# A change to a kernel

A Trainium2 kernel in raw Bass. Each change is traced through the code before it is run; then its result is given, and at the end why.

## The inputs

From the reference program:

~~~python
kernel_name = 'mk_metaformer_d1_conv_nchw256_r2_ce81ca'
~~~

The reference program's inputs, by name, type and shape:

~~~text
x: float32 [4, 128, 32, 32]
L0_conv_offset_w: float32 [27, 128, 3, 3]
L0_conv_offset_b: float32 [27]
L0_conv_dcn_w: float32 [128, 128, 3, 3]
L0_ffn_W_gat: float32 [128, 16]
L0_ffn_att_src: float32 [4, 4]
L0_ffn_att_dst: float32 [4, 4]
L0_ffn_b_gat: float32 [16]
L0_ffn_ln_gamma: float32 [16]
L0_ffn_ln_beta: float32 [16]
L0_ffn_W1: float32 [4, 128, 256]
L0_ffn_b1: float32 [4, 256]
L0_ffn_W2: float32 [4, 256, 128]
L0_ffn_b2: float32 [4, 128]
L0_ffn_edge_index: int32 [2, 524288]
~~~

## The kernel

This version passes the check below. Parts that the changes do not touch are left out, as marked.

~~~python
from contextlib import ExitStack
import concourse.bass as bass
from concourse import mybir
P = 128
ALU = mybir.AluOpType
ACT = mybir.ActivationFunctionType
AX = mybir.AxisListType
F32 = mybir.dt.float32
BF16 = mybir.dt.bfloat16
I32 = mybir.dt.int32
RMAX = bass.bass_isa.ReduceOp.max
class Steps:
    def __init__(self, sem):
        self.sem, self.base, self.n = sem, 0, 0
    def now(self):
        return self.base + self.n
    def add(self, ins):
        ins.then_inc(self.sem, 1)
        self.n += 1
def metaformer(nc, x, offw, offb, dcnw, wgat, att_s, att_d, b_gat, ln_g, ln_b, w1, b1, w2, b2, edges, out,
               general_always=False):
    B, C, H, W = x.shape
    HW = H * W
    M = B * HW
    NT = M // P
    TB = HW // P
    K = 9
    NOFF = 3 * K
    HEADS, NE = att_s.shape
    HE = HEADS * NE
    HID = w1.shape[2]
    NF = HID // P
    EC = edges.shape[1] // P
    SHIFTS = [0, 1, W, W + 1]
    FRONT = W + 1
    EPS_C, EPS_T = 1e-6, 1e-5
    SEG = 256
    NSEG = EC // SEG
    CAP = 64
    PCAP = 16
    PICKED = 104
    OWN = 56
    REST = 96
    SUB = 10
    NSUB = NT // 4
    PC = SUB * NSUB
    ROW = HEADS + HEADS * (NE + 1)
    VAL = HEADS * (NE + 1)
    LO = 64
    assert PC == OWN + REST // 4 and CAP // 8 + 1 == K and EC % SEG == 0 and NSEG * 2 == NT and M == LO * LO and NE == 4
    with ExitStack() as ctx:
        def sb(name, shape, dt=F32):
            return ctx.enter_context(nc.sbuf_tensor(name, shape, dt))
        def sem(name):
            return ctx.enter_context(nc.semaphore(name))
        cells = nc.dram_tensor("cells", [FRONT + M, 4 * C], F32)
        src_rows = nc.dram_tensor("src_rows", [M, ROW], F32)
        dst_rows = nc.dram_tensor("dst_rows", [M, HEADS], F32)
# ... lines 59 to 62 left out
        PH, PW = H + 2, W + 2
        padded = sb("padded", [P, B * PH * PW])
        ringed = padded[:, :].rearrange("p (b y x) -> p b y x", b=B, y=PH)
        onehots = padded[:, 0:4096].bitcast(BF16).rearrange("p (h a j c) -> p h a j c", h=2, a=2, j=LO)
        late_at = [0]
        def late(shape):
            n = 1
            for d in shape[1:]:
                n *= d
            late_at[0] += n
            assert late_at[0] <= B * PH * PW
            flat = padded[:, late_at[0] - n:late_at[0]]
            if len(shape) == 3:
                return flat.rearrange("p (a b) -> p a b", b=shape[2])
            return flat.rearrange("p (a b c) -> p a b c", b=shape[2], c=shape[3])
        arena = sb("arena", [P, 2 * EC + 2 * K * 4 * C])
        edge_i = arena[:, 0:2 * EC].bitcast(I32).rearrange("p (s e) -> p s e", s=2)
        edge_f = edge_i
        cell = arena[:, 2 * EC:].rearrange("p (u k c f) -> p u k c f", u=2, k=K, c=4)
        y_exp = arena[:, 0:NT * NE * C].rearrange("p (i e c) -> p i e c", i=NT, e=NE)
        NSC, NST = 6912, 2 * K * C
        scratch = sb("scratch", [P, NSC])
        samp = scratch[:, NSC - NST:].rearrange("p (u k c) -> p u k c", u=2, k=K)
        ident = sb("ident", [P, P])
        last_row = sb("last_row", [P, P])
        fold = sb("fold", [P, 2, P])
        offw_sb = sb("offw_sb", [P, K, 32])
        dcnw_sb = sb("dcnw_sb", [P, K, C])
        PROJ = HE + 2 * HEADS
        wgat_sb = sb("wgat_sb", [P, PROJ])
        w1_sb = sb("w1_sb", [P, NE, HID])
        w2_sb = sb("w2_sb", [P, NE, NF, C])
        b1_sb = sb("b1_sb", [P, NE, NF])
        b2_sb = sb("b2_sb", [P, NE, C])
        offb_sb = sb("offb_sb", [P, NOFF])
        small = sb("small", [P, 5, HE])
        iota_i = arena[:, 2 * EC:2 * EC + P].bitcast(I32)
        att_products = arena[:, 2 * EC + P:2 * EC + P + HE]
        iota_f = sb("iota_f", [P, P])
        lanes = sb("lanes", [P, LO, CAP // 2], BF16)
        part_i = sb("part_i", [P, 4], I32)
        part_f = sb("part_f", [P, 4])
        zero_bf = sb("zero_bf", [P, 2 * LO], BF16)
        zero_f = sb("zero_f", [P, 320])
        pool_gate = sb("pool_gate", [P, 2])
        dve_gate = sb("dve_gate", [P, 64])
        stats = sb("stats", [P, NT, 6])
        st_a = sb("st_a", [P, 3, NT])
        mean = sb("mean", [P, NT])
        rstd = sb("rstd", [P, NT])
        shift = sb("shift", [P, NT])
        idx_i = sb("idx_i", [P, NT, K], I32)
        corner_w = sb("corner_w", [P, NT, 4, K])
        keys = sb("keys", [P, SEG])
        kept = sb("kept", [P, CAP + 8])
        kept_i = sb("kept_i", [P, 3, CAP], I32)
        kept_lohi = sb("kept_lohi", [P, 2, CAP], BF16)
        pairs1 = sb("pairs1", [P, NSEG * PCAP])
        pairs2 = sb("pairs2", [P, PICKED + 8])
        lost = sb("lost", [P, 2])
        pk_i = sb("pk_i", [P, 4, PC], I32)
        pk_src = sb("pk_src", [P, PC], I32)
        pk_row = sb("pk_row", [P, PC])
        pk_lo = sb("pk_lo", [P, PC])
        pk_hi = sb("pk_hi", [P, PC])
        pk_void = sb("pk_void", [P, PC])
        hist_sb = sb("hist_sb", [P, LO])
        count = sb("count", [P, NT])
        trow = late([P, NT, ROW])
# ... lines 132 to 147 left out
        NR = 4
# ... lines 149 to 153 left out
        sums = late([P, NT, VAL])
        dn = late([P, 6, NT, HEADS])
        score = late([P, NT, NE])
        gate = late([P, NT, NE])
        cmp = scratch[:, 6656:6912].rearrange("p (n i) -> p n i", n=8)
        general_i = sb("general_i", [P, 1], I32)
        GC = 8
        g_edge = sb("g_edge", [P, 2, GC], I32)
        g_int = sb("g_int", [P, 2, GC], I32)
        g_lohi = sb("g_lohi", [P, 2, GC])
        beta_mean = sb("beta_mean", [P, NE])
        act_gate = sb("act_gate", [P, 4])
        off_sb = scratch[:, 0:NT * NOFF].rearrange("p (t c) -> p t c", c=NOFF)
        TK = NT * K
        OROWS = 8
        NCH = H // OROWS
        col_sums = scratch[:, NSC - 2 * OROWS * W - NOFF:NSC - NOFF].rearrange("p (u f) -> p u f", u=2)
        add_taps = scratch[:, NSC - NOFF:NSC]
        (py, px, cy, cx, hy0, hy1, hx0, hx1, mask) = (
            scratch[:, NT * NOFF + n * TK:NT * NOFF + (n + 1) * TK].rearrange("p (t k) -> p t k", k=K) for n in range(9))
        (cy_i, cx_i, by_i, bx_i, bt_i) = (
            scratch[:, NT * NOFF + (9 + n) * TK:NT * NOFF + (10 + n) * TK].bitcast(I32).rearrange("p (t k) -> p t k", k=K)
            for n in range(5))
        bigf = arena[:, NT * NE * C:NT * NE * C + NT * VAL]
        big = bigf[:, :].rearrange("p (i h f) -> p i h f", h=HEADS, f=NE + 1)
        at = NT * NE * C + NT * VAL
        rest = arena[0:32, at:at + 4 * (PICKED - OWN)]
        rest_top = arena[0:32, at + 4 * (PICKED - OWN):at + 4 * (PICKED - OWN) + REST + 8]
        N_ENDS = sum((FRONT > shift) + (shift > 0) for shift in SHIFTS)
        POOL_CONST = 9
        HID_CREDIT = 2
        QUARTER = [range(SUB * e // NE, SUB * (e + 1) // NE) for e in range(NE)]
        banks = [ctx.enter_context(nc.psum_tensor(f"bank{n}", [P, 512], F32)) for n in range(8)]
        x_in = [sem(f"x_in{b}") for b in range(B)]
        w_in, offw_in = sem("w_in"), sem("offw_in")
        ident_ready, ring_ready, pad_ready, add_ready = (sem(n) for n in ("ident_ready", "ring_ready", "pad_ready",
                                                                          "add_ready"))
        cols_done, cols_copied = sem("cols_done"), sem("cols_copied")
        e_in = sem("e_in")
        pool_step = sem("pool_step")
        x_turned, x_copied = sem("x_turned"), sem("x_copied")
        var_ready, root_done = sem("var_ready"), sem("root_done")
        zeros_ready, ends_out = sem("zeros_ready"), sem("ends_out")
        general_known = sem("general_known")
        g_rows_in = [[sem(f"general_{n}_in{u}") for n in ("src", "dst")] for u in range(2)]
        (g_step, g_free, g_edges_in, g_idx, g_lg, g_ex, g_spread, g_used, g_sums, g_gate) = (
            sem("general_" + n) for n in ("step", "free", "edges_in", "idx", "lg", "ex", "spread", "used", "sums",
                                          "gate"))
        normed, n_turned, n_copied = sem("normed"), sem("n_turned"), sem("n_copied")
        cells_out = [sem(f"cells_out{b}") for b in range(B)]
        off_done, off_read, mask_done = sem("off_done"), sem("off_read"), sem("mask_done")
        dve = sem("dve")
        sampled = sem("sampled")
        cells_in = [sem(f"cells_in{s}") for s in range(6)]
        scaled_a, scaled_v, turned, samp_ready, conv_done, conv_read = (
            sem(n) for n in ("scaled_a", "scaled_v", "turned", "samp_ready", "conv_done", "conv_read"))
        hot_ready, hist_done = sem("hot_ready"), sem("hist_done")
        hist_copied = sem("hist_copied")
        t_normed, t_turned, t_copied = sem("t_normed"), sem("t_turned"), sem("t_copied")
        table_in = sem("table_in")
        shift_ready, t_normed_a, w_att_ready = sem("shift_ready"), sem("t_normed_a"), sem("w_att_ready")
        proj_done, rows_ready, rows_out = sem("proj_done"), sem("rows_ready"), sem("rows_out")
        amax_ready, amax_done, last_done = sem("amax_ready"), sem("amax_done"), sem("last_done")
# ... lines 217 to 229 left out
        PARAMS = [(offb_sb[:, :], offb.partition_broadcast(P)), (dcnw_sb[:, :, :], dcnw), (wgat_sb[:, 0:HE], wgat),
# ... lines 231 to 237 left out
        def _(sp):
# ... lines 239 to 274 left out
                with sp.Fori(0, EC // GC) as it:
                    sp.wait_ge(g_free, it + 1)
                    for s in range(2):
                        sp.dma_start(g_edge[:, s, :], edges[s].rearrange("(p e) -> p e", p=P)[:, bass.ds(it * GC, GC)])\
                            .then_inc(g_edges_in, 16)
            for g in range(NT // 4):
                sp.wait_ge(res_copied, g + 1)
                b, h = divmod(g, TB // 4)
                sp.dma_start(out[b].rearrange("c h w -> c (h w)")[:, h * 512:(h + 1) * 512],
                             chan[:, g * 512:(g + 1) * 512]).then_inc(res_out, 16)
            sp.wait_ge(res_out, 16 * (NT // 4))
        @block.gpsimd
        def _(pool):
            st = Steps(pool_step)
            st.add(nc.gpsimd.memset(ident[:, :], 0.0))
            pool.wait_ge(pool_step, st.now())
            nc.gpsimd.affine_select(out=ident[:, :], in_=ident[:, :], compare_op=ALU.not_equal, fill=1.0,
                                    base=0, pattern=[[-1, P]], channel_multiplier=1).then_inc(ident_ready, 1)
            nc.gpsimd.memset(ringed[:, :, ::PH - 1, :], 0.0)
            nc.gpsimd.memset(ringed[:, :, 1:PH - 1, ::PW - 1], 0.0).then_inc(ring_ready, 1)
            st.add(nc.gpsimd.memset(last_row[:, :], 1.0))
            pool.wait_ge(pool_step, st.now())
            st.add(nc.gpsimd.affine_select(out=last_row[:, :], in_=last_row[:, :], compare_op=ALU.is_ge, fill=0.0,
                                           base=-(P - 1), pattern=[[0, P]], channel_multiplier=1))
            st.add(nc.gpsimd.iota(iota_i[:, :], [[1, P]], base=0, channel_multiplier=0))
            st.add(nc.gpsimd.iota(part_i[:, 0:1], [[0, 1]], base=0, channel_multiplier=1))
            st.add(nc.gpsimd.iota(by_i, [[0, B], [P // W, TB], [1, 3], [0, 3]], base=-1, channel_multiplier=0))
            st.add(nc.gpsimd.iota(bx_i, [[0, NT], [0, 3], [1, 3]], base=-1, channel_multiplier=0))
            st.add(nc.gpsimd.iota(bt_i, [[HW, B], [0, TB], [0, K]], base=FRONT, channel_multiplier=0))
            st.add(nc.gpsimd.iota(lanes[:, :, :], [[1, LO], [0, CAP // 2]], base=0, channel_multiplier=0,
                                  allow_small_or_imprecise_dtypes=True))
            assert st.n == POOL_CONST, st.n
            for b in range(B):
                pool.wait_ge(cells_out[b], 64)
            pool.wait_ge(ends_out, 16 * N_ENDS)
            for t in range(NT):
                u = t % 2
                if t % TB == 0:
                    pool.wait_ge(sampled, t // TB + 1)
                for g in range(3):
                    if t >= 2:
                        pool.wait_ge(turned, 3 * (t - 2) + g + 1)
                    for k in range(3 * g, 3 * g + 3):
                        nc.gpsimd.indirect_dma_start(
                            cell[:, u, k, :, :].rearrange("p c f -> p (c f)"), None, cells[:, :],
                            bass.IndirectOffsetOnAxis(ap=idx_i[:, t, k:k + 1], axis=0))\
                            .then_inc(cells_in[3 * u + g], 16)
            pool.wait_ge(amax_ready, 1)
            nc.gpsimd.partition_all_reduce(amax[:, :], amax_p[:, :], P, RMAX).then_inc(amax_done, 1)
            pool.wait_ge(rows_out, 64)
            for p in range(NSUB):
                u = p % 2
                if p == 0:
                    pool.wait_ge(pair_idx_ready, 1)
                if p * SUB < OWN <= (p + 1) * SUB - 1:
                    pool.wait_ge(pair_idx_ready, 2)
                if p >= 2:
                    pool.wait_ge(pair_used, p - 1)
                for c in range(SUB):
                    j = p * SUB + c
                    nc.gpsimd.indirect_dma_start(
                        src_got[:, u, c, :], None, src_rows[:, :],
                        bass.IndirectOffsetOnAxis(ap=pk_src[:, j:j + 1], axis=0)).then_inc(pair_in[u], 16)
                    nc.gpsimd.indirect_dma_start(
                        dst_got[:, u, c, :], None, dst_rows[:, :],
                        bass.IndirectOffsetOnAxis(ap=pk_i[:, 2, j:j + 1], axis=0)).then_inc(pair_in[u], 16)
            pool.wait_ge(lost_ready, 1)
            nc.gpsimd.partition_all_reduce(lost_all[:, :], lost[:, 0:1], P, RMAX).then_inc(lost_done, 1)
            pool.wait_ge(general_known, 1)
            general = pool.value_load(general_i[0:1, 0:1], min_val=0, max_val=1)
            with pool.If(general == 1):
                nc.gpsimd.memset(pool_gate[:, 0:2], 0.0).then_inc(g_gate, 1)
                with pool.Fori(0, EC // GC // 2) as it:
                    for u in range(2):
                        pool.wait_ge(g_idx, 2 * it + u + 1)
                        pool.wait_ge(g_gate, 2 * it + u + 1)
                        nc.gpsimd.tensor_tensor(pool_gate[:, 0:1], ident[:, 0:1], ident[:, 1:2], ALU.add).then_inc(g_gate, 1)
                        for c in range(GC):
                            nc.gpsimd.indirect_dma_start(
                                src_got[:, 0, c, :], None, src_rows[:, :],
                                bass.IndirectOffsetOnAxis(ap=src_idx[:, 0, c:c + 1], axis=0)).then_inc(g_rows_in[u][0], 16)
                            nc.gpsimd.indirect_dma_start(
                                dst_got[:, 0, c, :], None, dst_rows[:, :],
                                bass.IndirectOffsetOnAxis(ap=dst_idx[:, 0, c:c + 1], axis=0)).then_inc(g_rows_in[u][1], 16)
            pool.wait_ge(gates_ready, 1)
            for g in range(NT // 4):
                if g == NT // 4 - 1:
                    pool.wait_ge(y_ready, NE * NSUB + 2)
                for t in range(4 * g, 4 * g + 2):
                    ins = nc.gpsimd.tensor_scalar(y_exp[:, t, 1, :], y_exp[:, t, 1, :], gate[:, t, 1:2], None, ALU.mult)
                ins.then_inc(second_weighed, 1)
        @block.tensor
        def _(pe):
# ... lines 368 to 378 left out
            def add_columns(m):
                pe.wait_ge(cols_copied, m + 1)
                b, j = divmod(m, NCH)
                for q in range(2):
                    o = (2 * j + q) * 32
                    mm = nc.tensor.matmul(banks[4 + b][:, o:o + NOFF], col_sums[0:96, m % 2, q * P:(q + 1) * P],
                                          add_taps[0:96, :], start=True, stop=True)
                mm.then_inc(off_done, 1)
            pe.wait_ge(offw_in, 16)
# ... lines 388 to 413 left out
            pe.wait_ge(off_read, B)
            hist = banks[7][:, 0:2 * LO]
            nc.tensor.matmul(hist, zero_bf[:, :], zero_bf[:, :], start=True, stop=False).then_inc(hist_done, 1)
            def turn(m):
                t, g = divmod(m, 3)
                pe.wait_ge(scaled_a, m + 1)
                pe.wait_ge(scaled_v, m + 1)
                for j in range(3):
                    for c in range(4):
                        mm = nc.tensor.matmul(banks[g][:, j * P:(j + 1) * P], cell[:, t % 2, 3 * g + j, c, :], ident[:, :],
                                              is_transpose=True, start=(c == 0), stop=(c == 3))
                mm.then_inc(turned, 1)
            def weigh(m):
                t, g = divmod(m, 3)
                pe.wait_ge(samp_ready, m + 1)
                if g == 0 and t >= 2:
                    pe.wait_ge(conv_read, t - 1)
                for k in range(3 * g, 3 * g + 3):
                    mm = nc.tensor.matmul(banks[3 + t % 2][:, 0:C], samp[:, t % 2, k, :], dcnw_sb[:, k, :],
                                          start=(k == 0), stop=(k == K - 1))
                if g == 2:
                    mm.then_inc(conv_done, 1)
            for m in range(3 * NT):
# ... lines 437 to 439 left out
                if m % 6 == 5:
                    pe.wait_ge(hot_ready, m // 6 + 1)
                    for c in range(CAP // 2):
                        both = [onehots[:, h, :, :, c].rearrange("p a j -> p (a j)") for h in range(2)]
                        mm = nc.tensor.matmul(hist, both[0], both[1], start=False, stop=False)
                    mm.then_inc(hist_done, 1)
            weigh(3 * NT - 1)
            nc.tensor.matmul(hist, zero_bf[:, :], zero_bf[:, :], start=False, stop=True).then_inc(hist_done, 1)
            pe.wait_ge(w_att_ready, 1)
            for g in range(NT // 4 + 1):
# ... lines 450 to 456 left out
                if g >= 1:
                    pe.wait_ge(t_copied, g)
                    for t in range(4 * g - 4, 4 * g):
                        i = t % (NT // 2)
                        mm = nc.tensor.matmul(banks[2 + t // (NT // 2)][:, i * PROJ:(i + 1) * PROJ],
                                              chan[:, t * P:(t + 1) * P], wgat_sb[:, :], start=True, stop=True)
                    if g % (NT // 8) == 0:
                        mm.then_inc(proj_done, 1)
# ... lines 465 to 468 left out
            pe.wait_ge(rows_ready, 2)
            nc.tensor.matmul(banks[6][:, 0:ROW], last_row[:, :], trow[:, NT - 1, :], start=True, stop=True)\
                .then_inc(last_done, 1)
            half = NT // 2 * VAL
            sum_bank = [banks[0][:, 0:half], banks[1][:, 0:half]]
            for h in range(2):
                pe.wait_ge(t_copied, NT // 4)
                mm = nc.tensor.matmul(sum_bank[h], zero_f[:, 0:P], zero_f[:, 0:half], start=True, stop=False)
            mm.then_inc(spread_used, NR)
            def up(s, e):
                chunk = chan[:, s * 512:(s + 1) * 512]
                for f in range(NF):
                    n = e * NF + f
                    pe.wait_ge(hid_ready, NE * NF * s + n + 1)
                    nc.tensor.matmul(banks[4 + n % 2][:, :], w1_sb[:, e, f * P:(f + 1) * P], chunk,
                                     start=True, stop=True).then_inc(up_done, 1)
            def down(s, e):
                pe.wait_ge(hid_ready, NE * NF * s + (e + 1) * NF + HID_CREDIT)
                pe.wait_ge(y_ready, NE * s + e + 1)
                for q in range(4):
                    for f in range(NF):
                        mm = nc.tensor.matmul(banks[6 + e % 2][:, q * C:(q + 1) * C],
                                              hid[:, (e % 2) * NF + f, q * P:(q + 1) * P], w2_sb[:, e, f, :],
                                              start=(f == 0), stop=(f == NF - 1))
                mm.then_inc(down_done, 1)
            def add_pairs(s, u, e, last=False):
                for col in QUARTER[e]:
                    pe.wait_ge(spread_ready, SUB * s + col + 1)
                    for h in range(2):
                        mm = nc.tensor.matmul(sum_bank[h], lo_hot[:, u, col, :],
                                              spread[:, (u * SUB + col) % NR, h * NT // 2:(h + 1) * NT // 2, :],
                                              start=False, stop=(last and col == SUB - 1))
                    mm.then_inc(sums_done if last and col == SUB - 1 else spread_used, 1)
# ... lines 502 to 506 left out
            def pair_step(p, u):
                for e in range(NE):
                    up(p + 2, e)
                    add_pairs(p, u, e)
                    down(p + 2, e)
# ... lines 512 to 518 left out
            with pe.If(general == 1):
                for h in range(2):
                    mm = nc.tensor.matmul(sum_bank[h], zero_f[:, 0:P], zero_f[:, 0:half], start=True, stop=False)
                mm.then_inc(g_used, NR)
                with pe.Fori(0, EC // GC) as it:
# ... lines 524 to 530 left out
                for h in range(2):
                    mm = nc.tensor.matmul(sum_bank[h], zero_f[:, 0:P], zero_f[:, 0:half], start=False, stop=True)
                mm.then_inc(g_sums, 1)
            for e in range(NE + 1):
# ... lines 535 to 538 left out
            for g in range(NT // 4):
# ... lines 540 to 546 left out
                for q in range(4):
                    t = 4 * g + q
                    parts = [x_tok[:, t, :], y_exp[:, t, 0, :], y_exp[:, t, 1, :]]
                    for n, part in enumerate(parts):
                        mm = nc.tensor.matmul(banks[4 + g % 2][:, q * P:(q + 1) * P], part, ident[:, :],
                                              is_transpose=True, start=(n == 0), stop=(n == len(parts) - 1))
                mm.then_inc(res_turned, 1)
        @block.scalar
        def _(ac):
            def root(v, n):
                ac.wait_ge(var_ready, n)
                nc.scalar.sqrt(v, v).then_inc(root_done, 1)
            def x_tokens(b):
                for g in range(2 * b, 2 * b + 2):
                    ac.wait_ge(x_turned, g + 1)
                    nc.scalar.copy(x_tok[:, 4 * g:4 * g + 4, :], banks[6 + g % 2][:, :]).then_inc(x_copied, 1)
            def std(b):
                root(rstd[:, b * TB:(b + 1) * TB], b + 1)
            def ring_fill(b):
                for h in range(2):
                    g = 2 * b + h
                    ac.wait_ge(n_turned, g + 1)
                    nc.scalar.copy(ringed[:, b, 1 + 16 * h:17 + 16 * h, 1:W + 1],
                                   banks[2 + g % 2][:, :].rearrange("p (y x) -> p y x", x=W)).then_inc(n_copied, 1)
            def columns(b, chunks):
                for j in chunks:
                    m = b * NCH + j
                    ac.wait_ge(cols_done, m + 1)
                    if m >= 2:
                        ac.wait_ge(off_done, m - 1)
                    for kj in range(3):
                        rows = slice(32 * kj, 32 * kj + 32)
                        ins = nc.scalar.copy(col_sums[rows, m % 2, :].rearrange("p (y x) -> p y x", x=W),
                                             banks[m % 2][rows, 0:OROWS * PW].rearrange("p (y x) -> p y x", x=PW)
                                             [:, :, kj:kj + W])
                    ins.then_inc(cols_copied, 1)
            def sigmoid(b):
                ac.wait_ge(off_read, b + 1)
                nc.scalar.activation(mask[:, b * TB:(b + 1) * TB, :], off_sb[:, b * TB:(b + 1) * TB, 2 * K:3 * K],
                                     ACT.Sigmoid).then_inc(mask_done, 1)
# ... lines 587 to 606 left out
            def scale(m):
                t, g = divmod(m, 3)
                u = t % 2
                if m % (3 * TB) == 0:
                    ac.wait_ge(sampled, t // TB + 1)
                ac.wait_ge(cells_in[3 * u + g], 48 * (t // 2 + 1))
                for k in range(3 * g, 3 * g + 3):
                    for c in range(4 if k == K - 1 else 3):
                        ins = nc.scalar.activation(cell[:, u, k, c, :], cell[:, u, k, c, :], ACT.Copy,
                                                   scale=corner_w[:, t, c, k:k + 1])
                ins.then_inc(scaled_a, 1)
            def evict(m):
                t, g = divmod(m, 3)
                ac.wait_ge(turned, m + 1)
                nc.scalar.copy(samp[:, t % 2, 3 * g:3 * g + 3, :], banks[g][:, 0:3 * P]).then_inc(samp_ready, 1)
# ... lines 622 to 627 left out
            def token_std(b):
                root(rstd[:, b * TB:(b + 1) * TB], B + b + 1)
            def token_norm(b):
                ac.wait_ge(shift_ready, b + 1)
                for t in range(b * TB + 4, b * TB + 8):
                    ins = nc.scalar.activation(n_tok[:, t, :], x_tok[:, t, :], ACT.Identity,
                                               scale=rstd[:, t:t + 1], bias=shift[:, t:t + 1])
                ins.then_inc(t_normed_a, 1)
            def token_channels(g):
                ac.wait_ge(t_turned, g + 1)
                nc.scalar.copy(chan[:, g * 512:(g + 1) * 512], banks[g % 2][:, :]).then_inc(t_copied, 1)
# ... lines 639 to 652 left out
            def hidden(s, e):
                for f in range(NF):
                    n = e * NF + f
                    ac.wait_ge(up_done, NE * NF * s + n + 1)
                    nc.scalar.activation(hid[:, (e % 2) * NF + f, :], banks[4 + n % 2][:, :], ACT.Gelu,
                                         bias=b1_sb[:, e, f:f + 1]).then_inc(hid_ready, 1)
            def pair_exp(s):
                ac.wait_ge(pair_lg, s + 1)
                nc.scalar.activation(ex[:, :, :], lg[:, 3, :, :], ACT.Exp).then_inc(pair_ex, 1)
# ... lines 662 to 665 left out
            def pair_step(p, exp_after):
                for e in range(NE):
                    hidden(p + 2, e)
                    if e == exp_after:
                        pair_exp(p + 1)
# ... lines 671 to 688 left out
            def weigh_outputs(g):
                if g == NT // 4 - 1:
                    ac.wait_ge(y_ready, NE * NSUB + 2)
                for t in range(4 * g, 4 * g + 4):
                    for e in ((0,) if t % 4 < 2 else (0, 1)):
                        ins = nc.scalar.activation(y_exp[:, t, e, :], y_exp[:, t, e, :], ACT.Copy, scale=gate[:, t, e:e + 1])
                ins.then_inc(outputs_weighed, 1)
            def evict_results(g):
                ac.wait_ge(res_turned, g + 1)
                nc.scalar.copy(chan[:, g * 512:(g + 1) * 512], banks[4 + g % 2][:, :]).then_inc(res_copied, 1)
# ... lines 699 to 705 left out
        def _(ve):
            st = Steps(dve)
            V = nc.vector
            def done(ins):
                st.add(ins)
                ve.wait_ge(dve, st.now())
            roots = [0]
            def variance(i0, n, eps):
                s = stats[:, i0:i0 + n, :]
                a, d, v = (st_a[:, j, i0:i0 + n] for j in range(3))
                V.tensor_tensor(a, s[:, :, 1], s[:, :, 4], ALU.add)
                V.tensor_tensor(d, s[:, :, 1], s[:, :, 4], ALU.subtract)
                done(V.tensor_tensor(v, s[:, :, 2], s[:, :, 5], ALU.add))
                V.tensor_scalar(mean[:, i0:i0 + n], a, 0.5, None, ALU.mult)
                done(V.tensor_tensor(d, d, d, ALU.mult))
                done(V.scalar_tensor_tensor(out=v, in0=d, scalar=C / 4.0, in1=v, op0=ALU.mult, op1=ALU.add))
                V.tensor_scalar(rstd[:, i0:i0 + n], v, 1.0 / C, eps, ALU.mult, ALU.add).then_inc(var_ready, 1)
                roots[0] += 1
            def inverse(i0, n):
                ve.wait_ge(root_done, roots[0])
                done(V.reciprocal(rstd[:, i0:i0 + n], rstd[:, i0:i0 + n]))
            V.memset(offw_sb[:, :, NOFF:], 0.0).then_inc(pad_ready, 1)
            V.memset(zero_bf[:, :], 0.0)
            V.memset(zero_f[:, :], 0.0).then_inc(zeros_ready, 1)
            V.memset(lost[:, :], 0.0)
            V.memset(x_all[:, 0, :], 0.0)
            V.memset(fold[:, :, :], 0.0)
            done(V.memset(dve_gate[:, :], 0.0))
            ve.wait_ge(ident_ready, 1)
            for h in range(2):
                V.tensor_tensor(fold[:, h, h * LO:(h + 1) * LO], ident[:, 0:LO], ident[:, LO:P], ALU.add)
            done(V.tensor_tensor(add_taps, ident[:, 0:NOFF], ident[:, 32:32 + NOFF], ALU.add))
            V.tensor_tensor(add_taps, add_taps, ident[:, 64:64 + NOFF], ALU.add).then_inc(add_ready, 1)
            for b in range(B):
                for h in range(2):
                    ve.wait_ge(x_copied, 2 * b + h + 1)
                    for q in range(4):
                        t = b * TB + 4 * h + q
                        ins = V.bn_stats(stats[:, t, :], x_tok[:, t, :])
                done(ins)
                variance(b * TB, TB, EPS_C)
                inverse(b * TB, TB)
                for t in range(b * TB, (b + 1) * TB):
                    ins = V.tensor_scalar(n_tok[:, t, :], x_tok[:, t, :], mean[:, t:t + 1], rstd[:, t:t + 1],
                                          ALU.subtract, ALU.mult)
                ins.then_inc(normed, 1)
            ve.wait_ge(pool_step, POOL_CONST)
            V.tensor_copy(iota_f[:, :], iota_i[:, :])
            V.tensor_scalar(part_i[:, 1:2], part_i[:, 0:1], 5, None, ALU.arith_shift_right)
            done(V.tensor_scalar(part_i[:, 2:3], part_i[:, 0:1], W - 1, None, ALU.bitwise_and))
            done(V.tensor_copy(part_f[:, 1:3], part_i[:, 1:3]))
            def sampling(b):
                i = slice(b * TB, (b + 1) * TB)
                ve.wait_ge(off_done, NCH * (b + 1))
                o = banks[4 + b][:, 0:TB * 32].rearrange("p (t c) -> p t c", c=32)[:, :, 0:NOFF]
                st.add(V.tensor_tensor(off_sb[:, i, :], o, offb_sb[:, :].unsqueeze(1).to_broadcast([P, TB, NOFF]), ALU.add))
                V.tensor_scalar(py[:, i, :], by_i[:, i, :], part_f[:, 1:2], None, ALU.add)
                done(V.tensor_scalar(px[:, i, :], bx_i[:, i, :], part_f[:, 2:3], None, ALU.add))
                dyx = off_sb[:, i, 0:2 * K].rearrange("p t (k s) -> p t k s", s=2)
                V.tensor_tensor(py[:, i, :], py[:, i, :], dyx[:, :, :, 0], ALU.add).then_inc(off_read, 1)
                done(V.tensor_tensor(px[:, i, :], px[:, i, :], dyx[:, :, :, 1], ALU.add))
                for q, c in ((py, cy), (px, cx)):
                    ins = V.tensor_scalar(c[:, i, :], q[:, i, :], -0.5, 0.0, ALU.add, ALU.max)
                done(ins)
                V.tensor_scalar(cy_i[:, i, :], cy[:, i, :], float(H - 2), None, ALU.min)
                done(V.tensor_scalar(cx_i[:, i, :], cx[:, i, :], float(W - 2), None, ALU.min))
                V.tensor_copy(cy[:, i, :], cy_i[:, i, :])
                done(V.tensor_copy(cx[:, i, :], cx_i[:, i, :]))
                V.tensor_tensor(py[:, i, :], py[:, i, :], cy[:, i, :], ALU.subtract)
                V.tensor_tensor(px[:, i, :], px[:, i, :], cx[:, i, :], ALU.subtract)
                done(V.scalar_tensor_tensor(out=cy[:, i, :], in0=cy[:, i, :], scalar=float(W), in1=cx[:, i, :],
                                            op0=ALU.mult, op1=ALU.add))
                V.tensor_tensor(idx_i[:, i, :], cy[:, i, :], bt_i[:, i, :], ALU.add)
                for r, h0, h1 in ((py, hy0, hy1), (px, hx0, hx1)):
                    V.tensor_scalar(h0[:, i, :], r[:, i, :], -1.0, 1.0, ALU.mult, ALU.add)
                    ins = V.tensor_scalar(h1[:, i, :], r[:, i, :], -1.0, 2.0, ALU.mult, ALU.add)
                done(ins)
                for r, h0, h1 in ((py, hy0, hy1), (px, hx0, hx1)):
                    V.scalar_tensor_tensor(out=h0[:, i, :], in0=r[:, i, :], scalar=1.0, in1=h0[:, i, :],
                                           op0=ALU.add, op1=ALU.min)
                    ins = V.scalar_tensor_tensor(out=h1[:, i, :], in0=r[:, i, :], scalar=1.0, in1=h1[:, i, :],
                                                 op0=ALU.mult, op1=ALU.min)
                done(ins)
                ve.wait_ge(mask_done, b + 1)
                for h in (hx0, hx1):
                    V.tensor_scalar(h[:, i, :], h[:, i, :], 0.0, None, ALU.max)
                for h in (hy0, hy1):
                    ins = V.scalar_tensor_tensor(out=h[:, i, :], in0=h[:, i, :], scalar=0.0, in1=mask[:, i, :],
                                                 op0=ALU.max, op1=ALU.mult)
                done(ins)
                for c, (hy, hx) in enumerate(((hy0, hx0), (hy0, hx1), (hy1, hx0), (hy1, hx1))):
                    ins = V.tensor_tensor(corner_w[:, i, c, :], hy[:, i, :], hx[:, i, :], ALU.mult)
                done(ins)
                V.tensor_copy(act_gate[:, 2:3], ident[:, 0:1]).then_inc(sampled, 1)
            ve.wait_ge(w_in, 16 * len(PARAMS))
            done(V.tensor_scalar(small[:, 3:5, :], small[:, 3:5, :], 1.0 / HEADS, None, ALU.mult))
            done(V.tensor_reduce(beta_mean[:, :], small[:, 4, :].rearrange("p (h e) -> p e h", e=NE), AX.X, ALU.add))
            for n in range(2):
                done(V.tensor_tensor(att_products, wgat_sb[:, 0:HE], small[:, n, :], ALU.mult))
                done(V.tensor_reduce(wgat_sb[:, HE + n * HEADS:HE + (n + 1) * HEADS],
                                     att_products.rearrange("p (h e) -> p h e", e=NE), AX.X, ALU.add))
            V.tensor_copy(act_gate[:, 3:4], ident[:, 0:1]).then_inc(w_att_ready, 1)
            for b in range(B):
                sampling(b)
            ve.wait_ge(e_in, 32)
            def corner_tap(t, k):
                if k % 3 == 0:
                    ve.wait_ge(cells_in[3 * (t % 2) + k // 3], 48 * (t // 2 + 1))
                if k == K - 1:
                    return
                spot = cell[:, t % 2, k, 3, :]
                ins = V.tensor_scalar(spot, spot, corner_w[:, t, 3, k:k + 1], None, ALU.mult)
                if k % 3 == 2 or k == K - 2:
                    ins.then_inc(scaled_v, 1)
            def residual(t):
                ve.wait_ge(conv_done, t + 1)
                return V.tensor_tensor(x_tok[:, t, :], banks[3 + t % 2][:, 0:C], x_tok[:, t, :], ALU.add)
            for it in range(NT // 2):
                e_src = edge_f[:, 0, it * SEG:(it + 1) * SEG]
                e_dst = edge_f[:, 1, it * SEG:(it + 1) * SEG]
                ka = keys[:, :]
                done(V.tensor_scalar(ka, e_src, float(M - 1), -float(M), ALU.min, ALU.mult))
                done(V.scalar_tensor_tensor(out=ka, in0=ka, scalar=float(M * (M - 1) + 1), in1=e_dst, op0=ALU.add, op1=ALU.add))
                done(V.scalar_tensor_tensor(out=ka, in0=e_dst, scalar=float(M), in1=ka, op0=ALU.is_lt, op1=ALU.mult))
                for rnd in range(CAP // 8 + 1):
                    top = kept[:, 8 * rnd:8 * rnd + 8]
                    st.add(V.max(top, ka))
                    corner_tap(2 * it, rnd)
                    ve.wait_ge(dve, st.now())
                    if rnd < CAP // 8:
                        done(V.match_replace(ka, top, ka, 0.0))
                st.add(V.tensor_scalar(kept_i[:, 0, :], kept[:, 0:CAP], -1.0, None, ALU.add))
                V.tensor_tensor(lost[:, 0:1], lost[:, 0:1], kept[:, CAP:CAP + 1], ALU.max)
                V.scalar_tensor_tensor(out=lost[:, 1:2], in0=kept[:, PCAP:PCAP + 1], scalar=float(M) + 0.5,
                                       in1=lost[:, 1:2], op0=ALU.is_gt, op1=ALU.max)
                V.tensor_copy(pairs1[:, it * PCAP:(it + 1) * PCAP], kept[:, 0:PCAP])
                ve.wait_ge(dve, st.now())
                V.tensor_scalar(kept_i[:, 1, :], kept_i[:, 0, :], LO - 1, None, ALU.bitwise_and)
                st.add(V.tensor_scalar(kept_i[:, 2, :], kept_i[:, 0, :], 6, None, ALU.arith_shift_right))
                if it > 0:
                    residual(2 * it - 1).then_inc(conv_read, 1)
                ve.wait_ge(dve, st.now())
                st.add(V.tensor_copy(kept_lohi[:, :, :], kept_i[:, 1:3, :]))
                for k in range(3):
                    corner_tap(2 * it + 1, k)
                ve.wait_ge(dve, st.now())
                ve.wait_ge(hist_done, it + 1)
                for h in range(2):
                    digits = kept_lohi[:, h, :].rearrange("p (a c) -> p a c", a=2)
                    ins = V.tensor_tensor(onehots[:, h, :, :, :],
                                          lanes[:, :, :].unsqueeze(1).to_broadcast([P, 2, LO, CAP // 2]),
                                          digits.unsqueeze(2).to_broadcast([P, 2, LO, CAP // 2]), ALU.is_equal)
                    if h == 1:
                        ins.then_inc(hot_ready, 1)
                    for k in range(3 * h + 3, 3 * h + 6):
                        corner_tap(2 * it + 1, k)
                residual(2 * it).then_inc(conv_read, 1)
            done(residual(NT - 1))
            ve.wait_ge(hist_done, NT // 2 + 2)
            V.tensor_copy(hist_sb[0:LO, :], banks[7][0:LO, 0:LO])
            V.tensor_copy(hist_sb[LO:P, :], banks[7][LO:P, LO:2 * LO]).then_inc(hist_copied, 1)
            def token_variance(b):
                for t in range(b * TB, (b + 1) * TB):
                    ins = V.bn_stats(stats[:, t, :], x_tok[:, t, :])
                done(ins)
                variance(b * TB, TB, EPS_T)
            ve.wait_ge(cells_out[B - 1], 64)
            token_variance(0)
            for b in range(B):
                i = slice(b * TB, (b + 1) * TB)
                inverse(b * TB, TB)
                V.scalar_tensor_tensor(out=shift[:, i], in0=mean[:, i], scalar=-1.0, in1=rstd[:, i],
                                       op0=ALU.mult, op1=ALU.mult).then_inc(shift_ready, 1)
                for t in range(b * TB, b * TB + 4):
                    ins = V.tensor_scalar(n_tok[:, t, :], x_tok[:, t, :], mean[:, t:t + 1], rstd[:, t:t + 1],
                                          ALU.subtract, ALU.mult)
                ins.then_inc(t_normed, 1)
                if b < B - 1:
                    token_variance(b + 1)
                if b == 0:
                    V.memset(trow[:, :, :], 1.0)
            def token_rows(h):
                i = slice(h * NT // 2, (h + 1) * NT // 2)
                ve.wait_ge(proj_done, h + 1)
                pv = banks[2 + h][:, 0:NT // 2 * PROJ].rearrange("p (i f) -> p i f", f=PROJ)
                h_of = trow[:, i, HEADS:ROW].rearrange("p i (h f) -> p i h f", h=HEADS)[:, :, :, 1:]
                V.tensor_copy(h_of, pv[:, :, 0:HE].rearrange("p i (h e) -> p i h e", e=NE))
                V.tensor_copy(trow[:, i, 0:HEADS], pv[:, :, HE:HE + HEADS])
                st.add(V.tensor_copy(a_dst[:, i, :], pv[:, :, HE + HEADS:PROJ]))
                ve.wait_ge(dve, st.now())
                V.tensor_copy(act_gate[:, 1:2], ident[:, 0:1]).then_inc(rows_ready, 1)
            token_rows(0)
            def pick_pairs(tops, left, r0, n, last):
                for r in range(r0 // 8, (r0 + n) // 8):
                    top = tops[:, 8 * r:8 * r + 8]
                    done(V.max(top, left))
                    done(V.match_replace(left, top, left, 0.0))
                if last:
                    done(V.max(tops[:, r0 + n:r0 + n + 8], left))
# ... lines 905 to 931 left out
            V.tensor_tensor(dn[:, 0, :, :], a_src, a_dst[:, :, :], ALU.add)
            V.tensor_tensor(dn[:, 1, :, :], a_dst[:, :, :], last_tok[:, 0:HEADS].unsqueeze(1).to_broadcast([P, NT, HEADS]), ALU.add)
            done(V.tensor_tensor(dn[:, 2, :, :], a_dst[:, :, :], amax[:, 0:HEADS].unsqueeze(1).to_broadcast([P, NT, HEADS]), ALU.add))
            done(V.scalar_tensor_tensor(out=dn[:, 0:3, :, :], in0=dn[:, 0:3, :, :], scalar=0.2, in1=dn[:, 0:3, :, :],
                                        op0=ALU.mult, op1=ALU.max))
            V.tensor_tensor(dn[:, 0, :, :], dn[:, 0, :, :], dn[:, 2, :, :], ALU.subtract)
            V.tensor_tensor(dn[:, 1, :, :], dn[:, 1, :, :], dn[:, 2, :, :], ALU.subtract).then_inc(dn_ready, 1)
            def one_hots(u, lo, hi, n):
                V.tensor_tensor(lo_hot[:, u, 0:n, :], iota_f[:, :].unsqueeze(1).to_broadcast([P, n, P]),
                                lo.unsqueeze(2).to_broadcast([P, n, P]), ALU.is_equal)
                V.tensor_tensor(hi_hot[:, u, 0:n, :], iota_f[:, 0:NT].unsqueeze(1).to_broadcast([P, n, NT]),
                                hi.unsqueeze(2).to_broadcast([P, n, NT]), ALU.is_equal)
            def exponents(step, sg, dg, n):
                V.tensor_tensor(lg[:, 0, 0:n, :], sg[:, :, 0:HEADS], dg, ALU.add)
                step(V.tensor_tensor(lg[:, 1, 0:n, :], dg, amax[:, 0:HEADS].unsqueeze(1).to_broadcast([P, n, HEADS]), ALU.add))
                step(V.scalar_tensor_tensor(out=lg[:, 0:2, 0:n, :], in0=lg[:, 0:2, 0:n, :], scalar=0.2,
                                            in1=lg[:, 0:2, 0:n, :], op0=ALU.mult, op1=ALU.max))
                return V.tensor_tensor(lg[:, 3, 0:n, :], lg[:, 0, 0:n, :], lg[:, 1, 0:n, :], ALU.subtract)
            def messages(u, sg, n):
                return V.tensor_tensor(val[:, u, 0:n, :].rearrange("p c (h f) -> p c h f", h=HEADS),
                                       sg[:, :, HEADS:ROW].rearrange("p c (h f) -> p c h f", h=HEADS),
                                       ex[:, 0:n, :].unsqueeze(3).to_broadcast([P, n, HEADS, NE + 1]), ALU.mult)
            def spread_column(u, col):
                return V.tensor_tensor(spread[:, (u * SUB + col) % NR, :, :],
                                       hi_hot[:, u, col, :].unsqueeze(2).to_broadcast([P, NT, VAL]),
                                       val[:, u, col, :].unsqueeze(1).to_broadcast([P, NT, VAL]), ALU.mult)
            V.tensor_copy(act_gate[:, 2:3], ident[:, 0:1]).then_inc(y_ready, 1)
            V.tensor_copy(act_gate[:, 3:4], ident[:, 0:1]).then_inc(y_ready, 1)
            def hots(s, u):
                one_hots(u, pk_lo[:, s * SUB:(s + 1) * SUB], pk_hi[:, s * SUB:(s + 1) * SUB], SUB)
            def logits(s, u):
                ve.wait_ge(pair_in[u], 32 * SUB * (s // 2 + 1))
                exponents(done, src_got[:, u, :, :], dst_got[:, u, :, :], SUB).then_inc(pair_lg, 1)
            def weighted(s, u):
                ve.wait_ge(pair_ex, s + 1)
                done(messages(u, src_got[:, u, :, :], SUB))
                V.tensor_copy(act_gate[:, 1:2], ident[:, 0:1]).then_inc(pair_used, 1)
            def spreads(s, u, e):
                for col in QUARTER[e]:
                    ve.wait_ge(spread_used, SUB * s + col + 1)
                    spread_column(u, col).then_inc(spread_ready, 1)
            def outputs(s, e):
                ve.wait_ge(down_done, NE * s + e + 1)
                V.tensor_tensor(y_exp[:, s * 4:(s + 1) * 4, e, :],
                                banks[6 + e % 2][:, :].rearrange("p (q c) -> p q c", q=4),
                                b2_sb[:, e, :].unsqueeze(1).to_broadcast([P, 4, C]), ALU.add).then_inc(y_ready, 1)
            ve.wait_ge(t_turned, NT // 4)
            hots(0, 0)
            pick_pairs(pairs2, pairs1[:, :], OWN, PICKED - OWN, True)
            V.tensor_tensor(lost[:, 0:1], lost[:, 0:1], pairs2[:, PICKED:PICKED + 1], ALU.max).then_inc(picked, 1)
            outputs(0, 0)
# ... lines 983 to 989 left out
            outputs(1, 0)
            pick_pairs(rest_top, rest, 72, 24, True)
            done(V.tensor_tensor(lost[0:32, 0:1], lost[0:32, 0:1], rest_top[:, REST:REST + 1], ALU.max))
            V.tensor_copy(act_gate[:, 1:2], ident[:, 0:1]).then_inc(rest_picked, 1)
# ... lines 994 to 1032 left out
            own, lastw = dn[:, 0, :, :], dn[:, 1, :, :]
            done(V.tensor_tensor(lastw, lastw, count[:, :].unsqueeze(2).to_broadcast([P, NT, HEADS]), ALU.mult))
            rows4 = trow[:, :, HEADS:ROW].rearrange("p i (h f) -> p i h f", h=HEADS)
            last4 = last_tok[:, HEADS:ROW].rearrange("p (h f) -> p h f", h=HEADS)
            F = NE + 1
            for h in range(HEADS):
                V.tensor_tensor(rows4[:, :, h, :], rows4[:, :, h, :], own[:, :, h].unsqueeze(2).to_broadcast([P, NT, F]), ALU.mult)
                ins = V.tensor_tensor(big[:, :, h, :], last4[:, h, :].unsqueeze(1).to_broadcast([P, NT, F]),
                                      lastw[:, :, h].unsqueeze(2).to_broadcast([P, NT, F]), ALU.mult)
            done(ins)
            done(V.tensor_tensor(big, big, rows4, ALU.add))
# ... lines 1044 to 1048 left out
            with ve.If(general == 1):
# ... lines 1050 to 1052 left out
                G_STEPS = 5
                with ve.Fori(0, EC // GC // 2) as it:
                    for u in range(2):
                        gs = Steps(g_step)
                        gs.base = (2 * it + u) * G_STEPS + 1
                        def step(ins):
                            gs.add(ins)
                            ve.wait_ge(g_step, gs.now())
# ... lines 1061 to 1066 left out
                        step(V.tensor_copy(g_lohi[:, :, :], g_int[:, :, :]))
                        V.tensor_scalar(dve_gate[0:1, 0:1], iota_f[0:1, 0:1], 0.0, None, ALU.add).then_inc(g_free, 1)
                        ve.wait_ge(g_used, GC * (2 * it + u) + NR)
                        one_hots(0, g_lohi[:, 0, :], g_lohi[:, 1, :], GC)
# ... lines 1071 to 1091 left out
            t4 = tmp16[:, :, :].rearrange("p i (h e) -> p i h e", e=NE)
            done(V.tensor_tensor(t4, sums4[:, :, :, 1:], den.unsqueeze(3).to_broadcast([P, NT, HEADS, NE]), ALU.mult))
            def vec(n):
                return small[:, n, :].unsqueeze(1).to_broadcast([P, NT, HE])
            done(V.tensor_tensor(tmp16[:, :, :], tmp16[:, :, :], vec(2), ALU.add))
            mu, var = cmp[:, 0, :], cmp[:, 1, :]
            done(V.tensor_reduce(mu, tmp16[:, :, :], AX.X, ALU.add))
            done(V.scalar_tensor_tensor(out=tmp16[:, :, :], in0=mu.unsqueeze(2).to_broadcast([P, NT, HE]), scalar=-1.0 / HE,
                                        in1=tmp16[:, :, :], op0=ALU.mult, op1=ALU.add))
            sq = bigf[:, 0:NT * HE].rearrange("p (i f) -> p i f", f=HE)
# ... lines 1102 to 1106 left out
            done(V.reciprocal(var, var))
            done(V.tensor_tensor(tmp16[:, :, :], tmp16[:, :, :], var.unsqueeze(2).to_broadcast([P, NT, HE]), ALU.mult))
            done(V.tensor_tensor(tmp16[:, :, :], tmp16[:, :, :], vec(3), ALU.mult))
            done(V.tensor_reduce(score[:, :, :], tmp16[:, :, :].rearrange("p i (h e) -> p i e h", e=NE), AX.X, ALU.add))
            done(V.tensor_tensor(score[:, :, :], score[:, :, :], beta_mean[:, :].unsqueeze(1).to_broadcast([P, NT, NE]),
                                 ALU.add))
            top = cmp[:, 2, :]
            V.memset(wins_flat, 0.0)
            done(V.tensor_reduce(top, score[:, :, :], AX.X, ALU.max))
            V.tensor_tensor(gate[:, :, :], score[:, :, :], top.unsqueeze(2).to_broadcast([P, NT, NE]), ALU.subtract)\
                .then_inc(sc_ready, 1)
            wins = wins_flat.rearrange("p (i a b) -> p i a b", a=NE, b=NE)
            for a in range(NE - 1):
                n = NE - 1 - a
                ins = V.tensor_tensor(wins[:, :, a, a + 1:], score[:, :, a].unsqueeze(2).to_broadcast([P, NT, n]),
                                      score[:, :, a + 1:], ALU.is_ge)
            done(ins)
# ... lines 1124 to 1134 left out
            done(V.reciprocal(cmp[:, 5, :], cmp[:, 5, :]))
            done(V.tensor_tensor(gate[:, :, :], gate[:, :, :], cmp[:, 5, :].unsqueeze(2).to_broadcast([P, NT, NE]), ALU.mult))
            V.tensor_copy(act_gate[:, 2:3], ident[:, 0:1]).then_inc(gates_ready, 1)
            for g in range(NT // 4):
# ... lines 1139 to 1148 left out
_INS = ["x", "L0_conv_offset_w", "L0_conv_offset_b", "L0_conv_dcn_w", "L0_ffn_W_gat", "L0_ffn_att_src", "L0_ffn_att_dst",
        "L0_ffn_b_gat", "L0_ffn_ln_gamma", "L0_ffn_ln_beta", "L0_ffn_W1", "L0_ffn_b1", "L0_ffn_W2", "L0_ffn_b2",
        "L0_ffn_edge_index"]
def kernel(**inputs):
# ... lines 1153 to 1158 left out
    for name in _INS:
# ... lines 1160 to 1166 left out
        args.append(nc.dram_tensor(f"in_{name}_dram", a.shape, mb.dt.from_np(a.dtype), kind="ExternalInput").ap())
    args.append(nc.dram_tensor("out_0_dram", inputs["x"].shape, mb.dt.float32, kind="ExternalOutput").ap())
# ... lines 1169 to 1172 left out
~~~

## The check

Each version is built for the chip and then run in the instruction-level simulator with its race detector on. The run must end, and the outputs must be finite and agree with the reference within bounds. A version can fail by a data race, a semaphore race, a deadlock, NaN or inf, wrong values, a read of memory that it has not written, or a refusal by the build. The simulator fills memory that was never written with NaN and refuses most reads of bytes that still belong to an earlier tile.

## Change 1, to the kernel above

~~~diff
--- before.py
+++ after.py
@@ -99,7 +99,6 @@
         iota_i = arena[:, 2 * EC:2 * EC + P].bitcast(I32)
         att_products = arena[:, 2 * EC + P:2 * EC + P + HE]
         iota_f = sb("iota_f", [P, P])
-        lanes = sb("lanes", [P, LO, CAP // 2], BF16)
         part_i = sb("part_i", [P, 4], I32)
         part_f = sb("part_f", [P, 4])
         zero_bf = sb("zero_bf", [P, 2 * LO], BF16)
@@ -180,10 +179,11 @@
         rest = arena[0:32, at:at + 4 * (PICKED - OWN)]
         rest_top = arena[0:32, at + 4 * (PICKED - OWN):at + 4 * (PICKED - OWN) + REST + 8]
         N_ENDS = sum((FRONT > shift) + (shift > 0) for shift in SHIFTS)
-        POOL_CONST = 9
+        POOL_CONST = 8
         HID_CREDIT = 2
         QUARTER = [range(SUB * e // NE, SUB * (e + 1) // NE) for e in range(NE)]
         banks = [ctx.enter_context(nc.psum_tensor(f"bank{n}", [P, 512], F32)) for n in range(8)]
+        lanes = banks[5][:, 0:LO]
         x_in = [sem(f"x_in{b}") for b in range(B)]
         w_in, offw_in = sem("w_in"), sem("offw_in")
         ident_ready, ring_ready, pad_ready, add_ready = (sem(n) for n in ("ident_ready", "ring_ready", "pad_ready",
@@ -301,8 +301,6 @@
             st.add(nc.gpsimd.iota(by_i, [[0, B], [P // W, TB], [1, 3], [0, 3]], base=-1, channel_multiplier=0))
             st.add(nc.gpsimd.iota(bx_i, [[0, NT], [0, 3], [1, 3]], base=-1, channel_multiplier=0))
             st.add(nc.gpsimd.iota(bt_i, [[HW, B], [0, TB], [0, K]], base=FRONT, channel_multiplier=0))
-            st.add(nc.gpsimd.iota(lanes[:, :, :], [[1, LO], [0, CAP // 2]], base=0, channel_multiplier=0,
-                                  allow_small_or_imprecise_dtypes=True))
             assert st.n == POOL_CONST, st.n
             for b in range(B):
                 pool.wait_ge(cells_out[b], 64)
@@ -751,6 +749,7 @@
                 ins.then_inc(normed, 1)
             ve.wait_ge(pool_step, POOL_CONST)
             V.tensor_copy(iota_f[:, :], iota_i[:, :])
+            V.tensor_copy(lanes, iota_i[:, 0:LO])
             V.tensor_scalar(part_i[:, 1:2], part_i[:, 0:1], 5, None, ALU.arith_shift_right)
             done(V.tensor_scalar(part_i[:, 2:3], part_i[:, 0:1], W - 1, None, ALU.bitwise_and))
             done(V.tensor_copy(part_f[:, 1:3], part_i[:, 1:3]))
@@ -853,7 +852,7 @@
                 for h in range(2):
                     digits = kept_lohi[:, h, :].rearrange("p (a c) -> p a c", a=2)
                     ins = V.tensor_tensor(onehots[:, h, :, :, :],
-                                          lanes[:, :, :].unsqueeze(1).to_broadcast([P, 2, LO, CAP // 2]),
+                                          lanes.unsqueeze(1).unsqueeze(3).to_broadcast([P, 2, LO, CAP // 2]),
                                           digits.unsqueeze(2).to_broadcast([P, 2, LO, CAP // 2]), ALU.is_equal)
                     if h == 1:
                         ins.then_inc(hot_ready, 1)
~~~

### Trace

1. The diff, hunk by hunk.
 - Hunk 1 removes the SBUF tensor `lanes`, [P, 64, 32] BF16.
 - Hunk 2 sets `POOL_CONST` from 9 to 8 and defines `lanes = banks[5][:, 0:LO]`, PSUM, F32, columns 0 to 63 of bank 5.
 - Hunk 3 removes the Pool `iota` into `lanes`, one `pool_step` increment.
 - Hunk 4 adds `V.tensor_copy(lanes, iota_i[:, 0:LO])`, a Vector write to bank 5.
 - Hunk 5 makes the one-hot `tensor_tensor` read `lanes` from PSUM with a step-0 last dimension.

2. Pool count. The `st.add` calls left are: ident memset 1, last_row memset 2, last_row select 3, iota_i 4, part_i 5, by_i 6, bx_i 7, bt_i 8. The assert `st.n == POOL_CONST` holds at 8. `ve.wait_ge(pool_step, POOL_CONST)` now means that all eight have completed, iota_i included.

3. Operand rules. The copy reads int32 SBUF and writes F32 PSUM, a 4-byte dtype, which the Trainium skill's PSUM page allows for VectorE. The one-hot has one PSUM tensor input (`lanes`) and one SBUF input (`digits`), within the limit of one. `lanes` is [P,64]; `unsqueeze(1)` gives [P,1,64], `unsqueeze(3)` gives [P,1,64,1], broadcast to [P,2,64,32]. `digits` is [P,2,32], to [P,2,1,32], to the same shape. Values 0 to 63 match exactly between F32 and BF16. Mixed input dtypes are converted to fp32 on load.

4. Who else uses bank 5 between the write and the last one-hot read? `add_columns(m)` writes `banks[4 + b][:, o:o + NOFF]` with `b, j = divmod(m, NCH)`. Sizes: `PH = H + 2`; ring_fill copies 16 rows per 512 columns, so W = 32; with M = 4096? The assert `M == LO * LO` would give M = 4096 and NT = 32. Yet `x_tokens` covers two groups of four tiles per image, so TB = 8 and HW = 1024, H = W = 32, B = 4.

5. Correcting step 4: `M == LO * LO` does give 4096, hence B = 4, NT = 32, TB = 8. `add_columns` then reaches `banks[4 + b]` for b = 0 to 3, banks 4 to 7. With OROWS = 8, NCH = 4. For b = 1, m runs from 4 to 7, j from 0 to 3, and o = (2j+q)*32 runs 0, 32, ..., 224. Each matmul writes 27 columns: j = 0 writes bank 5 columns 0 to 26 and 32 to 58, on all 128 partitions.

6. Do those matmuls come after the copy? The copy stands after the loop `for b in range(B)` that ends with `ins.then_inc(normed, 1)` and after `pool_step` 8. The offset convolution of image 1 needs its normalised tokens, turned and copied into `ringed`. `normed` for b = 1 is earlier in Vector order than the copy, so the offset sums of image 1 can run before, during or after the copy. Nothing in the printed lines makes PE wait for the copy, or the copy wait for `off_done`. `sampling(1)` reads the bank afterwards: `ve.wait_ge(off_done, NCH * (b + 1))`, 8, then `o = banks[4 + b][:, 0:TB * 32]`, columns 0 to 255 of bank 5.

7. Could an ordering arise elsewhere? PE's chain to `add_columns(4)` passes `cols_copied`, `cols_done`, `n_copied`, `n_turned`, `normed`; the omitted lines 388 to 413 hold the loop. Any Vector increment that follows the copy would be needed: `w_att_ready`, `sampled` and `off_read` come after. `pe.wait_ge(off_read, B)` comes after the convolutions, since `off_read` of image b itself waits for `off_done`. For `off_read` 1 to precede image 1's matmuls an unseen wait would be required; none is printed. In that case the matmuls would still follow the copy and overwrite it.

8. What follows if no race were reported? If the copy lands first, the matmuls with `start=True` overwrite columns 0 to 26 and 32 to 58 with offsets; the one-hot then compares digits to offsets, so the histogram, hence `count`, is wrong. If the copy lands last, `sampling(1)` reads 0 to 63 as tile offsets for t = 0 and 1. Either order damages data: the first one-hot read at it = 0 needs both values intact in the same columns, after `sampling(1)`.

9. Other uses of bank 5. `weigh` uses banks 3 and 4, `turn` banks 0 to 2, hist bank 7, `x_tokens` copies from `banks[6 + g % 2]`, ring_fill from 2 and 3. `up` uses 4 and 5 but follows the histogram. Only the offset sums collide.

10. SBUF falls by 4 KiB, so space closes. The one-hot write into `padded` is unchanged, gated by `hist_done`.

11. Weighing. The Vector copy into bank 5 and the PE matmuls of image 1 touch the same bytes, and no printed wait orders them. Image 1's matmuls sit well within reach of the copy, as PE works through the images while Vector ends its normalising loop. With a race detector on, the unordered write pair should be met before any output comparison. Wrong values is the second possibility, should an unseen wait order the two. The forecast is a data race.

Verdict before the run: it fails with a data race (chance of passing: 3 in 100).

### Result

The version failed with a data race.

~~~text
PsumBankConflict: PSUM bank conflict (core 0): DVE WRITE(bank5) and the earlier PE WRITE(bank5) both use PSUM bank 5, partitions 0-31, and nothing orders them: the earlier instruction is PE instruction #76 and engine DVE is only synchronized with PE instructions through #69.
Prior Instruction I-1893 :  PE Matmult out=[dt.float32@bank5_set+32:[[512, 128], [1, 27]]] in=[dt.float32@scratch_set+6885:[[6912, 96], [1, 27]], dt.float32@scratch_set+6501:[[6912, 96], [1, 128]]] start_tensor_calc=True stop_tensor_calc=True tile_size=(128, 128) tile_position=(0, 0)  update:S[off_done]++1
Current Instruction I-7012 : DVE TensorCopy out=[dt.float32@bank5_set:[[512, 128], [1, 64]]] in=[dt.int32@arena_set+8192:[[17408, 128], [1, 64]]] 
~~~

## Trying a fix

Step 6 found it: in the message, DVE `TensorCopy` I-7012 writes bank 5 while `PE Matmult` I-1893, instruction #76, at column 32 of bank 5, is image 1's; DVE is synchronized only through #69. The copy must follow every `off_done` wait and `sampling(1)`'s read.

~~~diff
--- before.py
+++ after.py
@@ -750,5 +750,4 @@
             ve.wait_ge(pool_step, POOL_CONST)
             V.tensor_copy(iota_f[:, :], iota_i[:, :])
-            V.tensor_copy(lanes, iota_i[:, 0:LO])
             V.tensor_scalar(part_i[:, 1:2], part_i[:, 0:1], 5, None, ALU.arith_shift_right)
             done(V.tensor_scalar(part_i[:, 2:3], part_i[:, 0:1], W - 1, None, ALU.bitwise_and))
@@ -807,4 +806,5 @@
             for b in range(B):
                 sampling(b)
+            V.tensor_copy(lanes, iota_f[:, 0:LO])
             ve.wait_ge(e_in, 32)
             def corner_tap(t, k):
~~~

After the last `sampling`, `off_done` 16 covers all offset matmuls. `iota_f` replaces `iota_i`, whose bytes the gathers into `cell` may overwrite once `sampled` reaches 1. The `done` waits on the keys order the copy before the first one-hot. `up` writes bank 5 only after PE waited for `hot_ready` 16, past the last read. No count changes; a use of bank 5 in left-out lines is the remaining risk. Chance of passing: 91 in 100.

The patched version passed the check.

The run confirms that moving the copy behind the sampling loop clears the conflict and that `iota_f` serves as its source; the patched version was not run on a chip. The patch cures the fault and keeps `lanes` in PSUM. "every `off_done` wait" is too strong: for bank 5 the wait for 8 in `sampling(1)` and that function's read suffice. The forecast named left-out lines only as a risk.

## Why change 1 failed

The rule is in the Trainium skill's PSUM page: two engines on one bank and quadrant at once raise `PSUM_COLLISION`, so a wait has to stand between them. Before the change Vector touched bank 5 only after `off_done` had covered image 1, and `lanes` lay in SBUF behind `pool_step`. A chip would be harmed (not run): even without overlap in time, either order destroys the offsets or the lanes.

The trace in hindsight. The forecast was right. Step 6 decided it, and step 5's columns, 32 to 58 for q = 1, hold. Step 8 is false where the one-hot "needs both values intact in the same columns": the one-hot reads only `lanes`, and the offsets are read by `sampling(1)`. Step 7 leaned on left-out lines for a possible unseen wait; the message settles that none orders the pair. Step 11's second possibility, wrong values, is absent from the patched version, whose copy follows all offset sums and their reads.

To carry over. When a constant is moved into a PSUM bank, list every access whose computed bank index reaches it, and check that each one that touches the same bytes is ordered either before the constant's write, together with the last read of its result, or, as `up` is here, after the constant's last read, and that another engine's access to other columns of the same bank and quadrant is ordered against the constant's write and reads. If the write moves later, check that its source bytes still hold.
